# A change to a kernel

A Trainium2 kernel in raw Bass. Each change is traced through the code before it is run; then its result is given, and at the end why.

## The inputs

From the reference program:

~~~python
kernel_name = 'mk_conv_preact_d1_conv_nchw128_13a5b9'
~~~

The reference program's inputs, by name, type and shape:

~~~text
x: float32 [2, 128, 256, 256]
L0_conv_D: float32 [1, 128]
L0_conv_A_re0: float32 [128, 64]
L0_conv_A_im0: float32 [128, 64]
L0_conv_C_re0: float32 [2, 128, 64]
L0_conv_C_im0: float32 [2, 128, 64]
L0_conv_log_dt0: float32 [128]
L0_conv_A_re1: float32 [128, 64]
L0_conv_A_im1: float32 [128, 64]
L0_conv_C_re1: float32 [2, 128, 64]
L0_conv_C_im1: float32 [2, 128, 64]
L0_conv_log_dt1: float32 [128]
~~~

## The kernel

This version passes the check below. Parts that the changes do not touch are left out, as marked.

~~~python
import math
from contextlib import ExitStack
import concourse.bass as bass
from concourse import mybir
ALU = mybir.AluOpType
ACT = mybir.ActivationFunctionType
AX = mybir.AxisListType
F32 = mybir.dt.float32
F16 = mybir.dt.float16
I32 = mybir.dt.int32
P = 128
B, C, L = 2, 128, 256
N = 64
GC = 4
G = C // GC
UNITS = G * B
PAIRS = UNITS * 2
LOW, HIGH = 32, 8
ENT = LOW + HIGH
PART = 16
# ... lines 21 to 32 left out
Z_SCALE = 2.0 ** -15
# ... lines 34 to 37 left out
TWO_PI = 2.0 * math.pi
# ... lines 39 to 43 left out
SPLIT_LEAD = 3
# ... lines 45 to 49 left out
def conv_block(nc, x, D, params, coefs, out):
# ... lines 51 to 54 left out
    with ctx:
        def sb(name, shape, dt=F32, where=ctx):
            return where.enter_context(nc.sbuf_tensor(name, shape, dt))
        def pb(name, shape, where=ctx):
            return where.enter_context(nc.psum_tensor(name, shape, F32))
        def sem(name):
            return ctx.enter_context(nc.semaphore(name))
        x_sb = sb("x_sb", [P, 8, GC, 2 * L])
        W = sb("W", [P, 2, GC * 4, W_COLS], F16)
        d_bc = sb("d_bc", [P, C])
        y_bc = sb("y_bc", [P, C])
        ones = sb("ones", [P, P])
        eps_gn = sb("eps_gn", [P, 1])
        bst = sb("bst", [P, 2, 2, GC, 6])
        st = sb("st", [P, 2, 6])
        negm = sb("negm", [P, 2, 2])
        sq = sb("sq", [P, 2, 2])
# ... lines 72 to 76 left out
        t_coef = sb("t_coef", [P, 4, 2, 2, GC])
        turned = sb("turned", [P, 14, P])
        ident = sb("ident", [P, P])
# ... lines 80 to 83 left out
        ang = sb("ang", [P, 2, ENT * 2 * PART])
        osc = sb("osc", [P, 2, ENT * 2 * PART])
        g_a = sb("g_a", [P, 2, 2 * HIGH * 2 * PART])
        g_b = sb("g_b", [P, 2, 2 * HIGH * 2 * PART])
        krow = sb("krow", [P, 2 * HIGH, LOW])
        v16 = sb("v16", [P, 2, 2 * L], F16)
        l1 = sb("l1", [P, 1])
        rl1 = sb("rl1", [P, 1])
        l1_diag = sb("l1_diag", [P, P])
        y_half = sb("y_half", [P, PART])
        u_sb = sb("u_sb", [P, 4, 4, 2, P])
        xh = sb("xh", [P, 4, 4, 2, P], F16)
        xl = sb("xl", [P, 4, 4, 2, P], F16)
# ... lines 97 to 103 stand in the diff
        dt_pow = sb("dt_pow", [P, 2], where=gen)
        th = sb("th", [P, 2, 2 * N], where=gen)
        tau = sb("tau", [P, 2, 2 * N], where=gen)
        turns = sb("turns", [P, 2, 2 * N], where=gen)
        em = sb("em", [P, 2 * N], where=gen)
        ep = sb("ep", [P, 2 * N], where=gen)
        sin1 = sb("sin1", [P, 2 * N], where=gen)
# ... lines 111 to 131 stand in the diff
        gen_ps = pb("gen_ps", [P, 512])
        s_par = sem("modes_loaded")
        s_c = sem("coefficients_loaded")
        s_dbc = sem("d_broadcast")
        s_const = sem("constants_ready")
        s_dconst = sem("vector_constants_ready")
        s_v = sem("vector_chain")
        s_dt = sem("dt_ready")
        s_xz = sem("xz_ready")
        s_sqr = sem("squares_of_a_ready")
        s_tau = sem("tau_ready")
# ... lines 143 to 152 stand in the diff
        g_ang = sem("angles_ready")
        g_whole = sem("whole_turns_ready")
        g_frac = sem("fractions_ready")
        g_sine = sem("sines_ready")
        g_expo = sem("exponents_ready")
# ... lines 158 to 176 left out
        agg_done = sem("agg_done")
        stat_ps = sem("partition_sums_in_psum")
        negm_done = sem("negm_done")
        dev_done = sem("dev_done")
# ... lines 181 to 195 left out
        def x_pair(n):
            c = 2 * (n % 2)
            return x_sb[:, n // 2 % 8, c:c + 2, :]
# ... lines 199 to 201 left out
            return 2 * gg + 2 if gg < 2 else gg + 4
        def table(buf, c, i):
            return flat(buf, c, i).rearrange("p (e a h) -> p e a h", a=2, h=PART)
        def flat(buf, c, i):
            lo, hi = PIECES[i]
# ... lines 207 to 214 stand in the diff
            lo, hi = PIECES[i]
            rows = slice(2, 4) if i == 0 else slice(0, 2)
            return of_part(rows, c, hi - lo), per_entry(slice(0, HIGH) if i == 0 else slice(lo - HIGH, hi - HIGH))
        def exponent_operands(c, i):
            lo, hi = PIECES[i]
            return of_part(slice(4, 6), c, hi - lo), per_entry(
                slice(LOW, LOW + HIGH) if i == 0 else slice(lo - HIGH, hi - HIGH))
        def factor(c, kind, k):
            r = 6 + 4 * kind + 2 * k
            return of_part(slice(r, r + 2), c, HIGH)
        def g_of(buf, c):
            return buf[:, c % 2, :].rearrange("p (k e a h) -> p k e a h", k=2, e=HIGH, a=2)
        swapped = gen_ps[:, 0:HIGH * 2 * PART].rearrange("p (e a h) -> p e a h", e=HIGH, a=2)
        def timetable(j):
            for c in range(1, PARTS):
                at, r = (SECOND, j) if c == 1 else (LATER, j - THIRD_BEGINS - PART * (c - 2))
# ... lines 231 to 236 left out
        def _(sp):
            sp.dma_start(a_in[:, :], params).then_inc(s_par, 16)
            def load_x(U):
                sp.dma_start(x_sb[:, U % 8], x_v[U % 2, U // 2]).then_inc(x_loaded[U % 8], 16)
            def w_rows(g, first, last):
                return bass.AP(v_dram, (g * GC * 4 + first) * (2 * L),
                               [[2, P], [2 * L, last - first], [1, W_COLS]])
            def load_w(g):
                sp.dma_start(W[:, g % 2, :, :], w_rows(g, 0, GC * 4)).then_inc(w_loaded[g % 2], 16)
            def store_rows(c):
                sp.wait_ge(g_vhi, 2 * c + 2)
                sp.wait_ge(g_vlo, 2 * c + 2)
                for q in range(STRIPS):
                    ch = PART * c + PART // 2 * (q % 2)
                    sp.dma_start(v_dram.ap()[ch:ch + PART // 2, q // 2].rearrange("h l m -> h (l m)"),
                                 v16[32 * q:32 * q + PART // 2, :, :].rearrange("h l m -> h (l m)")).then_inc(g_vout, 16)
            sp.dma_start(c_in[:, :, :, :, :].rearrange("p i c a n -> p (i c a n)"), coefs).then_inc(s_c, 16)
# ... lines 254 to 267 left out
            for U in range(UNITS):
                if U + 8 < UNITS:
                    sp.wait_ge(u_done, 2 * U + 2)
                    sp.wait_ge(t_done, 2 * U + 2)
                    load_x(U + 8)
                if U:
                    sp.wait_ge(y_done, 4 * U)
                    sp.dma_start(out_v[(U - 1) % 2, (U - 1) // 2], t_sb[:, (U - 1) % 4, :, :]
                                 ).then_inc(stored[(U - 1) % 4], 16)
                if U == 6:
                    store_rows(1)
                if U % 8 == 6 and U > 6 and U // 8 + 1 < PARTS:
                    store_rows(U // 8 + 1)
                if U % 2 == 0 and U and U // 2 + 1 < G:
                    sp.wait_ge(s2_done, 4 * U)
                    if U % 8 == 6:
                        sp.wait_ge(g_vout, 16 * STRIPS * (U // 8 + 2))
                    load_w(U // 2 + 1)
            for c in (0, 2):
                sp.wait_ge(y_done, 2 * PAIRS - 2 + c)
# ... lines 288 to 291 left out
        def _(pool):
            pool.memset(ident[:, :], 0.0).then_inc(s_const, 1)
            pool.memset(ones[:, :], 1.0 / P).then_inc(s_const, 1)
# ... lines 295 to 297 left out
            pool.iota(steps[:, LOW:LOW + HIGH], pattern=[[LOW, HIGH]], base=0, channel_multiplier=0,
                      allow_small_or_imprecise_dtypes=True).then_inc(s_const, 1)
            pool.wait_ge(s_const, 5)
            pool.affine_select(out=ident[:, :], in_=ident[:, :], compare_op=ALU.not_equal, fill=1.0,
                               base=0, pattern=[[-1, P]], channel_multiplier=1).then_inc(s_const, 1)
# ... lines 303 to 328 stand in the diff
                m, r = negm[:, q, :], nw[:, q, 6:8]
                d = d_bc[:, GC * gg:GC * gg + GC].unsqueeze(1).to_broadcast([P, 2, GC])
                def wide(col):
                    return col.unsqueeze(2).to_broadcast([P, 2, GC])
                pool.wait_ge(rec_done, gg + 1)
# ... lines 334 to 337 left out
                pool.tensor_scalar(nw[:, q, 4:6], nw[:, q, 2:4], -0.5, 1.5, ALU.mult, ALU.add).then_inc(nw_done, 1)
# ... lines 339 to 343 left out
                pool.wait_ge(nw_done, gg * 6 + 6)
                pool.tensor_tensor(t_coef[:, gg % 4, 1, :, :], t_coef[:, gg % 4, 0, :, :], wide(m), ALU.mult
                                   ).then_inc(coef_done, 1)
                pool.wait_ge(coef_done, gg * 3 + 1)
                pool.tensor_scalar(t_coef[:, gg % 4, 0, :, :], t_coef[:, gg % 4, 0, :, :], 1.0, None, ALU.add
# ... lines 349 to 362 stand in the diff
                    ins = pool.tensor_scalar(t_sb[:, U % 4, c, :], x_sb[:, U % 8, c, :],
                                             t_coef[:, kk, 0, b, c:c + 1], t_coef[:, kk, 1, b, c:c + 1],
                                             ALU.mult, ALU.add)
                ins.then_inc(t_done, 1)
            def angles(c, i):
                pool.wait_ge(g_tab, 3 * c - 3)
                of, by = angle_operands(c, i)
                tt(table(ang, c, i), of, by, ALU.mult).then_inc(g_ang, 1)
            def exponents(c, i):
                pool.wait_ge(g_frac, 3 * c + i + 1)
                of, by = exponent_operands(c, i)
                tt(table(ang, c, i), of, by, ALU.mult).then_inc(g_expo, 1)
            def products(c, i):
                pool.wait_ge(g_mod, 3 * c + i + 1)
                pool.wait_ge(g_sine, 3 * c + i + 1)
                tt(flat(osc, c, i), flat(osc, c, i), flat(ang, c, i), ALU.mult).then_inc(g_tab, 1)
            def part_a(c, k):
                pool.wait_ge(g_tab, 3 * c + 1)
                pool.wait_ge(g_mode, c - 1)
                tt(g_of(g_a, c)[:, k], high(c), factor(c, 0, k), ALU.mult).then_inc(g_ga, 1)
            def part_sum(c, k):
                pool.wait_ge(g_gb, 2 * c + k + 1)
                pool.wait_ge(g_ga, 2 * c + k + 1)
                tt(g_of(g_a, c)[:, k], g_of(g_a, c)[:, k], g_of(g_b, c)[:, k], ALU.add).then_inc(g_sum, 1)
            def tables(j):
                for c, at, r in timetable(j):
# ... lines 389 to 391 left out
                        part_a(c, k)
                    for k in counted(at["sum"], r):
                        part_sum(c, k)
                    for i in counted(at["ang"], r):
                        angles(c, i)
# ... lines 397 to 424 stand in the diff
            act.activation(kw[:, 0, :], a_re, ACT.Square).then_inc(s_sqr, 1)
# ... lines 426 to 443 stand in the diff
                act.wait_ge(g_frac, 3 * c + i + 1)
                act.activation(flat(osc, c, i), flat(osc, c, i), ACT.Sin, bias=phase_2pi[:, 0:1],
                               scale=-TWO_PI).then_inc(g_sine, 1)
            def moduli(c, i):
                act.wait_ge(g_expo, 3 * c + i + 1)
                act.activation(flat(ang, c, i), flat(ang, c, i), ACT.Exp).then_inc(g_mod, 1)
            def root(gg):
                q = gg % 2
                ps = 8 * ((gg + 1) % 2)
                act.wait_ge(stat_ps, dev_count(gg))
                act.activation(ve[:, q, :], st_ps[:, ps + 4:ps + 6], ACT.Identity, bias=eps_gn[:, 0:1]
# ... lines 455 to 457 left out
            def deviation(gg):
                q = gg % 2
                means = st_ps[:, 8 * q:8 * q + 4].rearrange("p (u s) -> p u s", s=2)[:, :, 0]
                act.wait_ge(stat_ps, mean_count(gg))
                act.activation(negm[:, q, :], means, ACT.Copy, scale=-1.0).then_inc(negm_done, 1)
                act.wait_ge(negm_done, gg + 1)
                for u in range(2):
                    act.activation(sq[:, q, u:u + 1], st[:, q, 2 * u:2 * u + 1], ACT.Square,
                                   bias=negm[:, q, u:u + 1]).then_inc(dev_done, 1)
                act.wait_ge(dev_done, gg * 4 + 2)
                for u in range(2):
                    act.activation(st[:, 1 - q, 4 + u:5 + u], sq[:, q, u:u + 1], ACT.Identity,
                                   bias=st[:, q, 2 * u + 1:2 * u + 2]).then_inc(dev_done, 1)
            def split(n):
                if n >= PAIRS:
                    return
                kk, b = n // 4 % 4, n // 2 % 2
                act.wait_ge(coef_done, 3 * (n // 4) + 3)
                if n >= 4:
                    act.wait_ge(xl_done, n - 3)
                act.activation(u_sb[:, n % 4],
                               x_pair(n).rearrange("p c (s q t) -> p (c s) t q", s=2, t=2),
                               ACT.Identity, bias=u_coef[:, kk, 1, b:b + 1], scale=u_coef[:, kk, 0, b:b + 1]
                               ).then_inc(u_done, 1)
                act.wait_ge(u_done, n + 1)
                if n >= 4:
                    act.wait_ge(s1_done, n - 3)
                act.activation(xh[:, n % 4], u_sb[:, n % 4], ACT.Copy).then_inc(xh_done, 1)
            def z_hi(n):
                if n >= PAIRS:
# ... lines 488 to 491 left out
                act.activation(zh[:, n % 2], z_ps[:, n % 2].rearrange("p i (a r t) -> p (i a) t r", a=2, t=2)
                               [:, :, ::-1, ::-1], ACT.Copy, scale=Z_SCALE).then_inc(zh_done, 1)
            def tables(j):
                for c, at, r in timetable(j):
                    for i in counted(at["sine"], r):
# ... lines 497 to 535 stand in the diff
            deviation(1)
            for j in range(PAIRS):
                if j and j % 4 == 0 and j // 4 + 1 < G:
                    root(j // 4 + 1)
                split(j + SPLIT_LEAD)
# ... lines 541 to 543 left out
                if j == 2:
                    deviation(2)
                if j and j % 4 == 0 and j // 4 + 2 < G:
                    deviation(j // 4 + 2)
                tables(j)
        @block.tensor
# ... lines 550 to 560 stand in the diff
                pe.matmul(st_ps[:, 8 * q + 4:8 * q + 6], ones[:, :], st[:, q, 4:6], start=True, stop=True
# ... lines 562 to 568 stand in the diff
            def first_product(n):
                if n >= PAIRS:
                    return
                g = n // 4
# ... lines 573 to 581 left out
                for i in range(2):
                    row = 4 * (2 * (n % 2) + i)
                    for t in range(2):
                        n_mm = 0
                        for s in range(2):
                            for u, half in ((xh, 0), (xh, 1), (xl, 0)):
                                ins = pe.matmul(z_ps[:, n % 2, i, L * t:L * t + L], u[:, n % 4, 2 * i + s, t, :],
                                                W[:, g % 2, row + half, s:s + L], start=n_mm == 0, stop=n_mm == 5)
                                n_mm += 1
                ins.then_inc(s1_done, 1)
            def second_product(n):
# ... lines 593 to 596 left out
                for i in range(2):
                    row = 4 * (2 * (n % 2) + i) + 2
                    if n:
                        pe.wait_ge(y_done, 2 * n - 1 + i)
                    for s in range(2):
                        n_mm = 0
                        for t in range(2):
                            for z, half in ((zh, 0), (zh, 1), (zl, 0)):
                                ins = pe.matmul(y_ps[:, i, L * s:L * s + L], z[:, n % 2, 2 * i + t, s, :],
                                                W[:, w, row + half, t:t + L], start=n_mm == 0, stop=n_mm == 5)
                                n_mm += 1
# ... lines 608 to 614 stand in the diff
                pe.wait_ge(g_ybc, 2 * c)
                pe.matmul(gen_ps[:, 0:HIGH * 2 * PART], swap[:, :], flat(osc, c, 0), start=True, stop=True
                          ).then_inc(g_swap, 1)
            def mode_sums(c):
                half = PART // 2
                low = osc[:, c % 2, HIGH * 2 * PART:].rearrange("p (e a h) -> p e a h", a=2, h=PART)
                pe.wait_ge(g_tab, 3 * c + 3)
                pe.wait_ge(g_sum, 2 * c + 2)
                for h in range(half):
                    for q in range(STRIPS):
                        hh = half * (q % 2) + h
                        ins = pe.matmul(gen_ps[32 * q:32 * q + 32, 2 * HIGH * h:2 * HIGH * h + 2 * HIGH],
                                        low[:, :, q // 2, hh], g_of(g_a, c)[:, :, :, q // 2, hh], start=True, stop=True)
                ins.then_inc(g_mode, 1)
            def y_factor(c):
                pe.wait_ge(g_l1, 4 * c + 4)
                pe.matmul(gen_ps[:, 0:P], ones[:, :], l1_diag[:, :], start=True, stop=True).then_inc(g_yps, 1)
            def tables(j):
                for c, at, r in timetable(j):
                    if r == at["swap"]:
                        exchange(c)
                    if r == at["mode"]:
                        mode_sums(c)
# ... lines 638 to 668 stand in the diff
            for j in range(PAIRS):
                if j and j % 4 == 0 and j // 4 + 1 < G:
                    if j // 4 + 2 < G:
                        both_sums(j // 4 + 2)
                    else:
                        dev_sum(j // 4 + 1)
                first_product(j + 1)
                if j == 0:
                    dev_sum(1)
                tables(j)
                second_product(j)
                if j == 1:
                    mean_sum(2)
        @block.vector
        def _(dve):
            count = [0]
            def chain(ins):
                count[0] += 1
                ins.then_inc(s_v, 1)
                dve.wait_ge(s_v, count[0])
            def sums(n):
                if n >= PAIRS:
                    return
                U, q, u, c = n // 2, n // 4 % 2, n // 2 % 2, 2 * (n % 2)
                if c == 0:
                    dve.wait_ge(x_loaded[U % 8], 16 * (U // 8) + 16)
                for i in range(2):
                    dve.bn_stats(bst[:, q, u, c + i, :], x_sb[:, U % 8, c + i, :]).then_inc(bn_done, 1)
                if c == 2:
                    dve.wait_ge(bn_done, 2 * (n - 4) + 2)
                    dve.bn_aggr(st[:, q, 2 * u:2 * u + 2], bst[:, q, u].rearrange("p c s -> p (c s)")
                                ).then_inc(agg_done, 1)
            def root_reciprocal(gg):
                dve.wait_ge(sd_done, gg + 1)
                dve.reciprocal(r0[:, gg % 2, :], sd[:, gg % 2, :]).then_inc(rec_done, 1)
            def z_lo(n):
# ... lines 705 to 709 left out
                for s in range(2):
                    ins = dve.scalar_tensor_tensor(zl[:, k, :, s, :], z_v[:, :, 1 - s, ::-1], Z_SCALE,
                                                   zh[:, k, :, s, :], ALU.mult, ALU.subtract)
                ins.then_inc(zl_done, 1)
            def results(n):
                U, ch = n // 2, GC * (n // 4) + 2 * (n % 2)
                dve.wait_ge(t_done, n + 1)
                if n % PART == 0:
                    dve.wait_ge(g_ybc, 2 * (n // PART) + 2)
                for i in range(2):
# ... lines 720 to 722 left out
                    dve.scalar_tensor_tensor(t_v, y_v, y_bc[:, ch + i:ch + i + 1], t_v,
                                             ALU.mult, ALU.add).then_inc(y_done, 1)
            def whole_turns(c, i):
                dve.wait_ge(g_ang, 3 * c + i + 1)
                if c:
                    dve.wait_ge(g_mode, c - 1)
                dve.tensor_scalar(flat(osc, c, i), flat(ang, c, i), phase[:, 0:1], MAGIC, ALU.add, ALU.add
                                  ).then_inc(g_whole, 1)
            def fractions(c, i):
                dve.wait_ge(g_whole, 3 * c + i + 1)
                dve.scalar_tensor_tensor(flat(osc, c, i), flat(osc, c, i), MAGIC, flat(ang, c, i),
                                         ALU.subtract, ALU.subtract).then_inc(g_frac, 1)
# ... lines 735 to 737 left out
            def rows_out(c):
# ... lines 739 to 742 left out
                dve.tensor_reduce(l1[:, :], krow[:, :, :], AX.XY, ALU.add, apply_absolute_value=True).then_inc(g_l1, 1)
            forward = krow[:, 0:HIGH, :].rearrange("p m b -> p (m b)")[:, ::-1]
            backward = krow[:, HIGH:, :].rearrange("p m b -> p (m b)")
            def rows_high(c):
# ... lines 747 to 750 left out
                dve.reciprocal(rl1[:, :], l1[:, :]).then_inc(g_l1, 1)
# ... lines 752 to 756 left out
            def rows_low(c):
                for d, k in enumerate((forward, backward)):
                    dve.wait_ge(g_vhi, 2 * c + d + 1)
                    dve.scalar_tensor_tensor(v16[:, 1, L * d:L * d + L], k, rl1[:, 0:1], v16[:, 0, L * d:L * d + L],
                                             ALU.mult, ALU.subtract).then_inc(g_vlo, 1)
                dve.tensor_scalar(l1_diag[:, :], ident[:, :], l1[:, 0:1], None, ALU.mult
                                  ).then_inc(g_l1, 1)
            def y_scales(c):
                both_axes = gen_ps[:, 0:P].rearrange("p (a e h) -> p a e h", a=2, e=2)[:, :, :, 0:PART // 2]
                half = y_half[:, :].rearrange("p (e h) -> p e h", e=2)
# ... lines 767 to 788 left out
            w0, w1, w2 = (wk[:, i, :] for i in range(3))
            dve.memset(phase[0:N, :], 0.25).then_inc(s_dconst, 1)
            dve.memset(phase[N:P, :], 0.0).then_inc(s_dconst, 1)
            dve.memset(phase_2pi[0:N, :], 0.5 * math.pi).then_inc(s_dconst, 1)
            dve.memset(phase_2pi[N:P, :], 0.0).then_inc(s_dconst, 1)
            dve.memset(gen_ps[:, :], 0.0).then_inc(s_dconst, 1)
            def clamp(r, src):
                chain(dve.tensor_scalar(r, src, -87.0, 88.0, ALU.max, ALU.min))
            def exponent(k, r):
                chain(dve.tensor_scalar(k, r, 1.0 / math.log(2.0), MAGIC, ALU.mult, ALU.add))
                chain(dve.tensor_scalar(k, k, MAGIC, None, ALU.subtract))
            def remainder(k, r, part):
                chain(dve.scalar_tensor_tensor(r, k, -part, r, ALU.mult, ALU.add))
            def two_to(power, k):
                chain(dve.tensor_scalar(power.bitcast(I32), k, 127.0, float(2 ** 23), ALU.add, ALU.mult))
            def horner(res, r, f):
                if f == 5040.0:
                    ins = dve.tensor_scalar(res, r, 1.0 / f, None, ALU.mult)
                else:
                    ins = dve.scalar_tensor_tensor(res, res, 1.0 / f, r, ALU.add, ALU.mult)
                count[0] += 1
                ins.then_inc(s_v, 1)
            def horner_ready():
                dve.wait_ge(s_v, count[0])
            dve.wait_ge(s_par, 16)
            dk, dr = wk[:, 0, 0:2], wk[:, 1, 0:2]
            clamp(dr, ldt)
            exponent(dk, dr)
            remainder(dk, dr, LN2_HI)
            remainder(dk, dr, LN2_LO)
            two_to(dt_pow[:, :], dk)
            for f in (5040.0, 720.0, 120.0, 24.0, 6.0, 2.0, 1.0):
                horner(dt[:, :], dr, f)
                horner_ready()
            dve.scalar_tensor_tensor(dt[:, :], dt[:, :], 1.0, dt_pow[:, :], ALU.add, ALU.mult).then_inc(s_dt, 1)
            dve.wait_ge(s_dt, 1)
            for a in range(2):
                cols = slice(a * N, a * N + N)
                dve.tensor_scalar(th[:, 0, cols], a_im[:, cols], dt[:, a:a + 1], None, ALU.mult)
                ins = dve.tensor_scalar(th[:, 1, cols], a_im[:, cols], dt[:, a:a + 1], float(LOW), ALU.mult, ALU.mult)
            chain(ins)
            chain(dve.tensor_scalar(turns[:, :, :], th[:, :, :], 1.0 / TWO_PI, MAGIC, ALU.mult, ALU.add))
            chain(dve.tensor_scalar(turns[:, :, :], turns[:, :, :], MAGIC, None, ALU.subtract))
            chain(dve.scalar_tensor_tensor(tau[:, :, :], turns[:, :, :], -TP1, th[:, :, :], ALU.mult, ALU.add))
# ... lines 833 to 840 stand in the diff
            def exponents(i):
# ... lines 842 to 911 stand in the diff
                dve.wait_ge(g_gb, k + 1)
                dve.tensor_tensor(g_of(g_a, 0)[:, k], g_of(g_a, 0)[:, k], g_of(g_b, 0)[:, k], ALU.add).then_inc(g_sum, 1)
            rows_out(0)
            root_reciprocal(0)
# ... lines 916 to 920 left out
            for i in range(3):
                whole_turns(1, i)
            for i in range(3):
                fractions(1, i)
# ... lines 925 to 927 left out
            for j in range(PAIRS):
# ... lines 929 to 961 left out
~~~

## The check

Each version is built for the chip and then run in the instruction-level simulator with its race detector on. The run must end, and the outputs must be finite and agree with the reference within bounds. A version can fail by a data race, a semaphore race, a deadlock, NaN or inf, wrong values, a read of memory that it has not written, or a refusal by the build. The simulator fills memory that was never written with NaN and refuses most reads of bytes that still belong to an earlier tile.

## Change 1, to the kernel above

~~~diff
--- before.py
+++ after.py
@@ -97,7 +97,7 @@
         zh = sb("zh", [P, 2, 4, 2, P], F16)
         zl = sb("zl", [P, 2, 4, 2, P], F16)
         gen = ExitStack()
-        srcs = sb("srcs", [P, 14, N], where=gen)
+        srcs = sb("srcs", [P, 14, 2, N], where=gen)
         a_in = sb("a_in", [P, 4 * N + 2], where=gen)
         c_in = sb("c_in", [P, 2, 2, 2, N], where=gen)
         dt = sb("dt", [P, 2], where=gen)
@@ -111,21 +111,22 @@
         sinh = sb("sinh", [P, 2 * N], where=gen)
         sinh2 = sb("sinh2", [P, 2 * N], where=gen)
         wk = sb("wk", [P, 3, 2 * N], where=gen)
-        kw = sb("kw", [P, 6, 2 * N], where=gen)
-        kc = sb("kc", [P, 6, 2, 2 * N], where=gen)
+        kw = sb("kw", [P, 12, 2 * N], where=gen)
+        kc = sb("kc", [P, 4, 2, 2 * N], where=gen)
+        xz = sb("xz", [P, 2 * N], where=gen)
+        tau_in = sb("tau_in", [P, 2 * N], where=gen)
         gen.close()
         t_sb = sb("t_sb", [P, 4, GC, 2 * L])
         a_re = a_in[:, 0:2 * N]
         a_im = a_in[:, 2 * N:4 * N]
         ldt = a_in[:, 4 * N:4 * N + 2]
-        xz = srcs[:, 4:6, :].rearrange("p a n -> p (a n)")
         genp = ExitStack()
-        p_turn = pb("p_turn", [N, 2, 512], where=genp)
-        p_kturn = pb("p_kturn", [N, 2, 512], where=genp)
+        p_turn = pb("p_turn", [P, 2, 512], where=genp)
+        p_kturn = pb("p_kturn", [P, 2, 512], where=genp)
         genp.close()
         z_ps = pb("z_ps", [P, 2, 2, 512])
         genq = ExitStack()
-        p_first = pb("p_first", [N, 14, PART], where=genq)
+        p_first = pb("p_first", [P, 2, 512], where=genq)
         genq.close()
         y_ps = pb("y_ps", [P, 2, 512])
         st_ps = pb("st_ps", [P, 512])
@@ -143,10 +144,11 @@
         s_k = sem("pool_mode_chain")
         s_sin = sem("mode_sines_ready")
         s_ksrc = sem("k_sources_ready")
+        s_kdup = sem("k_sources_doubled")
         s_turn = sem("turned_in_psum")
         s_turned = sem("turned_in_sbuf")
         s_first = sem("first_turned_in_psum")
-        s_firsted = sem("first_turned_in_sbuf")
+        s_firsted = sem("first_k_imaginary_in_sbuf")
         s_kturn = sem("k_turned_in_psum")
         s_kturned = sem("k_turned_in_sbuf")
         s_as = sem("scalar_statistics_chain")
@@ -207,8 +209,12 @@
             return buf[:, c % 2, lo * 2 * PART:hi * 2 * PART]
         def high(c):
             return table(osc, c, 0)
+        def first_rows(rows):
+            bank, r = (0, rows.start) if rows.start < 6 else (1, rows.start - 6)
+            return p_first[:, bank, PART * r:PART * r + 2 * PART].rearrange("p (a h) -> p a h", a=2)
         def of_part(rows, c, e):
-            return turned[:, rows, PART * c:PART * c + PART].unsqueeze(1).to_broadcast([P, e, 2, PART])
+            of = turned[:, rows, PART * c:PART * c + PART] if c or rows.start >= 10 else first_rows(rows)
+            return of.unsqueeze(1).to_broadcast([P, e, 2, PART])
         def per_entry(cols):
             return steps[:, cols].unsqueeze(2).unsqueeze(3).to_broadcast([P, cols.stop - cols.start, 2, PART])
         def angle_operands(c, i):
@@ -303,26 +309,10 @@
             pool.wait_ge(s_const, 6)
             pool.tensor_copy(swap[:, 0:N], ident[:, N:P]).then_inc(s_const, 1)
             pool.tensor_copy(swap[:, N:P], ident[:, 0:N]).then_inc(s_const, 1)
-            count = [0]
-            def after(*instructions):
-                for ins in instructions:
-                    ins.then_inc(s_k, 1)
-                count[0] += len(instructions)
-                pool.wait_ge(s_k, count[0])
             def tt(out, a, b, op):
                 return pool.tensor_tensor(out, a, b, op)
-            k = [kw[:, i, :] for i in range(6)]
-            c_re = c_in[:, 0].rearrange("p c a n -> p c (a n)")
-            c_im = c_in[:, 1].rearrange("p c a n -> p c (a n)")
-            def both(row):
-                return row.unsqueeze(1).to_broadcast([P, 2, 2 * N])
             pool.wait_ge(s_sqr, 2)
-            after(tt(k[2], k[0], k[1], ALU.add))
-            pool.wait_ge(s_tau, 1)
-            pool.wait_ge(s_c, 16)
-            after(tt(kc[:, 0], c_re, both(a_re), ALU.mult), tt(kc[:, 1], c_im, both(a_im), ALU.mult),
-                  tt(kc[:, 2], c_re, both(a_im), ALU.mult), tt(kc[:, 3], c_im, both(a_re), ALU.mult))
-            after(tt(kc[:, 4], kc[:, 0], kc[:, 1], ALU.add), tt(kc[:, 5], kc[:, 2], kc[:, 3], ALU.subtract))
+            pool.tensor_tensor(kw[:, 2, :], kw[:, 0, :], kw[:, 1, :], ALU.add).then_inc(s_k, 1)
             pool.wait_ge(s_dbc, 16)
             def newton(gg):
                 q = gg % 2
@@ -349,14 +339,17 @@
                                    ).then_inc(coef_done, 1)
                 pool.tensor_scalar(u_coef[:, gg % 4, :, :], nw[:, q, 6:10].rearrange("p (c u) -> p c u", c=2),
                                    U_SCALE, None, ALU.mult).then_inc(coef_done, 1)
-            def split(n):
+            def low(n):
                 if n >= PAIRS:
                     return
-                U, kk, b = n // 2, n // 4 % 4, n // 2 % 2
                 pool.wait_ge(xh_done, n + 1)
                 if n >= 4:
                     pool.wait_ge(s1_done, n - 3)
                 pool.tensor_tensor(xl[:, n % 4], u_sb[:, n % 4], xh[:, n % 4], ALU.subtract).then_inc(xl_done, 1)
+            def residual(n):
+                if n >= PAIRS:
+                    return
+                U, kk, b = n // 2, n // 4 % 4, n // 2 % 2
                 if U >= 4:
                     pool.wait_ge(stored[U % 4], 16 * (U // 4))
                 for c in (2 * (n % 2), 2 * (n % 2) + 1):
@@ -397,28 +390,34 @@
                     for i in counted(at["expo"], r):
                         exponents(c, i)
             newton(0)
-            pool.wait_ge(s_turned, 4)
+            pool.wait_ge(s_turned, 2)
             for i in range(3):
                 angles(1, i)
+            low(0)
+            low(1)
             pool.wait_ge(s_kturn, 1)
-            for n in range(3):
-                split(n)
+            residual(0)
+            low(2)
+            residual(1)
+            residual(2)
             newton(1)
             for j in range(PAIRS):
                 if j and j % 4 == 0 and j // 4 + 1 < G:
                     newton(j // 4 + 1)
-                split(j + SPLIT_LEAD)
+                low(j + SPLIT_LEAD)
+                residual(j + SPLIT_LEAD)
                 tables(j)
         @block.scalar
         def _(act):
             junk = u_sb[:, 0:2].rearrange("p k c t q -> p (k c t q)")
             def unit_mean(U):
                 act.wait_ge(x_loaded[U], 16)
-                act.wait_ge(s_as, 2 * U)
-                act.activation(junk, x_sb[:, U].rearrange("p c w -> p (c w)"), ACT.Copy, scale=-1.0 / (GC * 2 * L),
-                               accum_out=negm[:, 0, U:U + 1]).then_inc(s_as, 1)
+                if U:
+                    act.wait_ge(s_as, U)
+                act.activation(junk, x_sb[:, U].rearrange("p c w -> p (c w)"), ACT.Copy, scale=1.0 / (GC * 2 * L),
+                               accum_out=st[:, 0, 2 * U:2 * U + 1]).then_inc(s_as, 1)
             def unit_squares(U):
-                act.wait_ge(s_as, 2 * U + 1)
+                act.wait_ge(s_as, U + 2)
                 act.activation(junk, x_sb[:, U].rearrange("p c w -> p (c w)"), ACT.Square,
                                bias=negm[:, 0, U:U + 1], accum_out=sq[:, 0, U:U + 1]).then_inc(s_as, 1)
             act.wait_ge(s_par, 16)
@@ -426,18 +425,17 @@
             act.activation(kw[:, 1, :], a_im, ACT.Square).then_inc(s_sqr, 1)
             act.wait_ge(s_dt, 1)
             for a in range(2):
-                act.activation(srcs[:, 4 + a, :], a_re[:, a * N:a * N + N], ACT.Copy, scale=dt[:, a:a + 1]
+                act.activation(xz[:, a * N:a * N + N], a_re[:, a * N:a * N + N], ACT.Copy, scale=dt[:, a:a + 1]
                                ).then_inc(s_xz, 1)
+            for half in range(2):
+                for a in range(2):
+                    act.activation(srcs[:, 4 + a, half, :], a_re[:, a * N:a * N + N], ACT.Copy, scale=dt[:, a:a + 1]
+                                   ).then_inc(s_xz, 1)
             unit_mean(0)
-            act.wait_ge(s_first, 1)
-            for half in range(2):
-                act.activation(turned[N * half:N * half + N, 0:6, 0:PART], p_first[:, 0:6, :], ACT.Copy
-                               ).then_inc(s_firsted, 1)
+            unit_mean(1)
             act.wait_ge(s_tau, 1)
-            act.activation(sin1[:, :], srcs[:, 0:2, :].rearrange("p a n -> p (a n)"), ACT.Sin, scale=TWO_PI
-                           ).then_inc(s_sin, 1)
-            act.activation(sinh[:, :], srcs[:, 0:2, :].rearrange("p a n -> p (a n)"), ACT.Sin, scale=math.pi
-                           ).then_inc(s_sin, 1)
+            act.activation(sin1[:, :], tau_in[:, :], ACT.Sin, scale=TWO_PI).then_inc(s_sin, 1)
+            act.activation(sinh[:, :], tau_in[:, :], ACT.Sin, scale=math.pi).then_inc(s_sin, 1)
             act.wait_ge(s_sin, 2)
             act.activation(sinh2[:, :], sinh[:, :], ACT.Square).then_inc(s_sin, 1)
             def sines(c, i):
@@ -497,39 +495,40 @@
                         sines(c, i)
                     for i in counted(at["mod"], r):
                         moduli(c, i)
-            def turned_rows(rows, cols, src, done):
-                for half in range(2):
-                    act.activation(turned[N * half:N * half + N, rows, cols], src, ACT.Copy,
-                                   scale=-1.0 if half and rows.start == 6 else 1.0).then_inc(done, 1)
+            def turned_rows(first, last, src, done):
+                act.activation(turned[:, first:last, PART:P], src[:, 0:(last - first) * P].rearrange(
+                    "p (r h) -> p r h", h=P)[:, :, PART:P], ACT.Copy).then_inc(done, 1)
+            def doubled(kind):
+                act.wait_ge(s_ksrc, kind + 1)
+                rows = slice(6 + 4 * kind, 10 + 4 * kind)
+                act.activation(srcs[:, rows, 1, :], srcs[:, rows, 0, :], ACT.Copy, scale=1.0 if kind else -1.0
+                               ).then_inc(s_kdup, 1)
+            act.wait_ge(stat_ps, 1)
+            act.activation(negm[:, 0, :], st_ps[:, 0:4].rearrange("p (u s) -> p u s", s=2)[:, :, 0], ACT.Copy,
+                           scale=-1.0).then_inc(negm_done, 1)
+            act.wait_ge(negm_done, 1)
+            unit_squares(0)
             act.wait_ge(s_dconst, 4)
             for i in range(3):
                 sines(0, i)
-            unit_squares(0)
             for i in range(3):
                 moduli(0, i)
-            unit_mean(1)
             unit_squares(1)
             act.wait_ge(s_as, 4)
-            act.activation(st[:, 0, 0:4].rearrange("p (u s) -> p u s", s=2)[:, :, 0], negm[:, 0, :], ACT.Copy,
-                           scale=-1.0).then_inc(agg_done, 1)
-            act.activation(st[:, 0, 0:4].rearrange("p (u s) -> p u s", s=2)[:, :, 1], sq[:, 0, :], ACT.Copy,
-                           scale=1.0 / (GC * 2 * L)).then_inc(agg_done, 1)
+            act.activation(st[:, 1, 4:6], sq[:, 0, :], ACT.Copy, scale=1.0 / (GC * 2 * L)).then_inc(dev_done, 4)
+            for kind in range(2):
+                doubled(kind)
             act.wait_ge(s_first, 2)
-            for kind in range(2):
-                rows = slice(6 + 4 * kind, 10 + 4 * kind)
-                turned_rows(rows, slice(0, PART), p_first[:, rows, :], s_firsted)
-            deviation(0)
+            act.activation(turned[:, 10:14, 0:PART], p_first[:, 1, 4 * PART:8 * PART].rearrange("p (r h) -> p r h", h=PART),
+                           ACT.Copy).then_inc(s_firsted, 1)
             root(0)
             act.wait_ge(s_turn, 1)
-            turned_rows(slice(0, 4), slice(PART, P), p_turn[:, 0, :].rearrange("p (r h) -> p r h", h=P)[:, :, PART:P],
-                        s_turned)
-            turned_rows(slice(4, 6), slice(PART, P), p_turn[:, 1, 0:256].rearrange("p (r h) -> p r h", h=P)[:, :, PART:P],
-                        s_turned)
-            split(0)
+            turned_rows(0, 4, p_turn[:, 0], s_turned)
+            turned_rows(4, 6, p_turn[:, 1], s_turned)
             act.wait_ge(s_kturn, 1)
             for kind in range(2):
-                turned_rows(slice(6 + 4 * kind, 10 + 4 * kind), slice(PART, P),
-                            p_kturn[:, kind, :].rearrange("p (r h) -> p r h", h=P)[:, :, PART:P], s_kturned)
+                turned_rows(6 + 4 * kind, 10 + 4 * kind, p_kturn[:, kind], s_kturned)
+            split(0)
             split(1)
             z_hi(0)
             split(2)
@@ -550,11 +549,14 @@
         def _(pe):
             def mean_sum(gg):
                 q = gg % 2
-                pe.wait_ge(agg_done, gg * 2 + 2)
                 if gg:
+                    pe.wait_ge(agg_done, gg * 2)
                     pe.wait_ge(ve_done, gg)
-                pe.matmul(st_ps[:, 8 * q:8 * q + 4], ones[:, :], st[:, q, 0:4], start=True, stop=True
-                          ).then_inc(stat_ps, 1)
+                else:
+                    pe.wait_ge(s_as, 2)
+                out, src = (t.rearrange("p (u s) -> p u s", s=2)[:, :, 0:2 if gg else 1]
+                            for t in (st_ps[:, 8 * q:8 * q + 4], st[:, q, 0:4]))
+                pe.matmul(out, ones[:, :], src, start=True, stop=True).then_inc(stat_ps, 1)
             def dev_sum(gg):
                 q = (gg + 1) % 2
                 pe.wait_ge(dev_done, gg * 4 + 4)
@@ -562,7 +564,7 @@
                           ).then_inc(stat_ps, 1)
             def both_sums(gg):
                 q = gg % 2
-                pe.wait_ge(agg_done, gg * 2 + 2)
+                pe.wait_ge(agg_done, gg * 2)
                 pe.wait_ge(dev_done, gg * 4)
                 pe.matmul(st_ps[:, 8 * q:8 * q + 6], ones[:, :], st[:, q, :], start=True, stop=True
                           ).then_inc(stat_ps, 1)
@@ -608,7 +610,7 @@
                     ins.then_inc(s2_done, 1)
             def keep_clock_up(n):
                 for _ in range(n):
-                    pe.matmul(y_ps[:, 1, :], ident[:, :], turned[:, 0:4, :].rearrange("p r h -> p (r h)"),
+                    pe.matmul(y_ps[:, 1, 0:2 * P], ident[:, :], turned[:, 0:2, :].rearrange("p r h -> p (r h)"),
                               start=True, stop=True)
             def exchange(c):
                 pe.wait_ge(g_tab, 3 * c + 1)
@@ -638,31 +640,36 @@
                     if r == at["y"]:
                         y_factor(c)
             def turn_first(r):
-                return pe.transpose(p_first[:, r, :], srcs[0:PART, r, :], ident[0:PART, 0:PART])
+                bank, k = (0, r) if r < 6 else (1, r - 6)
+                return pe.transpose(p_first[:, bank, PART * k:PART * k + PART],
+                                    srcs[0:PART, r].rearrange("p d n -> p (d n)"), ident[0:PART, 0:PART])
             def turn(dst, r):
-                return pe.transpose(dst, srcs[:, r, :], ident[:, :])
+                return pe.transpose(dst, srcs[:, r].rearrange("p d n -> p (d n)"), ident[:, :])
             pe.wait_ge(s_const, 8)
-            pe.wait_ge(s_xz, 2)
-            pe.wait_ge(s_tau, 1)
-            for r in range(6):
+            pe.wait_ge(s_tau, 2)
+            for r in range(4):
+                turn_first(r)
+            pe.wait_ge(s_xz, 6)
+            for r in range(4, 6):
                 ins = turn_first(r)
             ins.then_inc(s_first, 1)
             for r in range(6):
                 ins = turn(p_turn[:, r // 4, 128 * (r % 4):128 * (r % 4) + 128], r)
             ins.then_inc(s_turn, 1)
+            mean_sum(0)
+            exchange(0)
+            dev_sum(0)
             pe.wait_ge(s_ksrc, 2)
+            pe.wait_ge(s_kdup, 2)
             for r in range(6, 14):
                 ins = turn_first(r)
             ins.then_inc(s_first, 1)
-            exchange(0)
-            mean_sum(0)
-            dev_sum(0)
             mode_sums(0)
             for r in range(8):
                 ins = turn(p_kturn[:, r // 4, 128 * (r % 4):128 * (r % 4) + 128], 6 + r)
             ins.then_inc(s_kturn, 1)
             y_factor(0)
-            pe.wait_ge(s_turned, 4)
+            pe.wait_ge(s_turned, 2)
             keep_clock_up(3)
             first_product(0)
             mean_sum(1)
@@ -833,8 +840,9 @@
             chain(dve.scalar_tensor_tensor(tau[:, :, :], turns[:, :, :], -TP2, tau[:, :, :], ALU.mult, ALU.add))
             chain(dve.scalar_tensor_tensor(tau[:, :, :], turns[:, :, :], -TP3, tau[:, :, :], ALU.mult, ALU.add))
             chain(dve.tensor_scalar(tau[:, :, :], tau[:, :, :], 1.0 / TWO_PI, -0.5, ALU.mult, ALU.max))
-            dve.tensor_scalar(srcs[:, 0:4, :].rearrange("p r n -> p (r n)"), tau[:, :, :].rearrange("p l n -> p (l n)"),
-                              0.5, None, ALU.min).then_inc(s_tau, 1)
+            halves = tau[:, :, :].rearrange("p l (a n) -> p (l a) n", a=2).unsqueeze(2).to_broadcast([P, 4, 2, N])
+            dve.tensor_scalar(srcs[:, 0:4], halves, 0.5, None, ALU.min).then_inc(s_tau, 1)
+            dve.tensor_scalar(tau_in[:, :], tau[:, 0, :], 0.5, None, ALU.min).then_inc(s_tau, 1)
             def angles(i):
                 of, by = angle_operands(0, i)
                 dve.tensor_tensor(table(ang, 0, i), of, by, ALU.mult).then_inc(g_ang, 1)
@@ -842,70 +850,79 @@
                 of, by = exponent_operands(0, i)
                 dve.wait_ge(g_frac, i + 1)
                 dve.tensor_tensor(table(ang, 0, i), of, by, ALU.mult).then_inc(g_expo, 1)
-            rden = kw[:, 2, :]
-            dve.wait_ge(s_xz, 2)
-            clamp(w1, xz)
-            exponent(w0, w1)
-            dve.wait_ge(s_firsted, 2)
+            rden = kw[:, 3, :]
+            b_re, b_im, e_re, e_im = (kw[:, i, :] for i in range(4, 8))
+            f_re, f_im, p0, p1 = (kw[:, i, :] for i in range(8, 12))
+            dve.wait_ge(s_k, 1)
+            chain(dve.reciprocal(rden, kw[:, 2, :]))
+            dve.wait_ge(s_first, 1)
             dve.wait_ge(s_const, 5)
             dve.wait_ge(s_dconst, 2)
             angles(0)
             angles(1)
+            angles(2)
+            whole_turns(0, 0)
+            dve.wait_ge(s_xz, 2)
+            clamp(w1, xz[:, :])
+            whole_turns(0, 1)
+            fractions(0, 0)
+            exponent(w0, w1)
+            whole_turns(0, 2)
+            fractions(0, 1)
             remainder(w0, w1, LN2_HI)
-            whole_turns(0, 0)
-            angles(2)
+            fractions(0, 2)
             remainder(w0, w1, LN2_LO)
-            fractions(0, 0)
-            whole_turns(0, 1)
+            exponents(0)
             horner(em[:, :], w1, 5040.0)
-            whole_turns(0, 2)
+            dve.scalar_tensor_tensor(b_re, a_re, 2.0, rden, ALU.mult, ALU.mult)
             horner_ready()
             horner(em[:, :], w1, 720.0)
-            fractions(0, 1)
+            exponents(1)
             horner_ready()
             horner(em[:, :], w1, 120.0)
-            fractions(0, 2)
-            horner_ready()
+            chain(dve.scalar_tensor_tensor(b_im, a_im, 2.0, rden, ALU.mult, ALU.mult))
             horner(em[:, :], w1, 24.0)
-            exponents(0)
+            exponents(2)
             horner_ready()
             horner(em[:, :], w1, 6.0)
-            exponents(1)
             horner_ready()
             horner(em[:, :], w1, 2.0)
-            exponents(2)
+            two_to(w2, w0)
+            horner(em[:, :], w1, 1.0)
             horner_ready()
-            horner(em[:, :], w1, 1.0)
-            two_to(w2, w0)
             chain(dve.tensor_tensor(em[:, :], em[:, :], w2, ALU.mult))
-            dve.wait_ge(s_k, 1)
-            dve.reciprocal(rden, rden)
             dve.tensor_tensor(ep[:, :], em[:, :], w2, ALU.add)
             chain(dve.scalar_tensor_tensor(em[:, :], w2, -1.0, em[:, :], ALU.add, ALU.add))
-            k4, k5 = kw[:, 4, :], kw[:, 5, :]
             def both(row):
                 return row.unsqueeze(1).to_broadcast([P, 2, 2 * N])
             dve.wait_ge(s_sin, 3)
-            dve.scalar_tensor_tensor(k4, sinh2[:, :], -2.0, ep[:, :], ALU.mult, ALU.mult)
-            chain(dve.tensor_tensor(k5, ep[:, :], sin1[:, :], ALU.mult))
-            dve.tensor_tensor(k4, k4, em[:, :], ALU.add)
-            chain(dve.scalar_tensor_tensor(k5, k5, 2.0, rden, ALU.mult, ALU.mult))
-            dve.wait_ge(s_k, 7)
-            chain(dve.scalar_tensor_tensor(k4, k4, 2.0, rden, ALU.mult, ALU.mult))
-            dve.tensor_tensor(kc[:, 1], kc[:, 5], both(k5), ALU.mult)
-            dve.tensor_tensor(kc[:, 3], kc[:, 4], both(k5), ALU.mult)
-            dve.tensor_tensor(kc[:, 0], kc[:, 4], both(k4), ALU.mult)
-            chain(dve.tensor_tensor(kc[:, 2], kc[:, 5], both(k4), ALU.mult))
+            dve.scalar_tensor_tensor(e_re, sinh2[:, :], -2.0, ep[:, :], ALU.mult, ALU.mult)
+            chain(dve.tensor_tensor(e_im, ep[:, :], sin1[:, :], ALU.mult))
+            dve.tensor_tensor(p1, e_im, b_im, ALU.mult)
+            chain(dve.tensor_tensor(e_re, e_re, em[:, :], ALU.add))
+            dve.tensor_tensor(p0, e_re, b_re, ALU.mult)
+            dve.tensor_tensor(f_im, e_im, b_re, ALU.mult)
+            chain(dve.tensor_tensor(w0, e_re, b_im, ALU.mult))
+            dve.tensor_tensor(f_re, p0, p1, ALU.add)
+            chain(dve.tensor_tensor(f_im, f_im, w0, ALU.subtract))
+            dve.wait_ge(s_c, 16)
+            c_re = c_in[:, 0].rearrange("p c a n -> p c (a n)")
+            c_im = c_in[:, 1].rearrange("p c a n -> p c (a n)")
+            dve.tensor_tensor(kc[:, 0], c_re, both(f_re), ALU.mult)
+            chain(dve.tensor_tensor(kc[:, 1], c_im, both(f_im), ALU.mult))
+            dve.tensor_tensor(kc[:, 2], c_re, both(f_im), ALU.mult)
             part = [kc[:, i].rearrange("p c (a n) -> p (c a) n", a=2) for i in range(4)]
-            dve.tensor_tensor(srcs[:, 6:10, :], part[0], part[1], ALU.add).then_inc(s_ksrc, 1)
-            dve.tensor_tensor(srcs[:, 10:14, :], part[2], part[3], ALU.subtract).then_inc(s_ksrc, 1)
+            dve.tensor_tensor(srcs[:, 6:10, 0, :], part[0], part[1], ALU.subtract).then_inc(s_ksrc, 1)
+            chain(dve.tensor_tensor(kc[:, 3], c_im, both(f_re), ALU.mult))
+            dve.tensor_tensor(srcs[:, 10:14, 0, :], part[2], part[3], ALU.add).then_inc(s_ksrc, 1)
             for i in range(3):
                 dve.wait_ge(g_mod, i + 1)
                 dve.tensor_tensor(flat(osc, 0, i), flat(osc, 0, i), flat(ang, 0, i), ALU.mult).then_inc(g_tab, 1)
-            dve.wait_ge(s_firsted, 6)
+            dve.wait_ge(s_first, 2)
             dve.wait_ge(g_tab, 1)
             for k in range(2):
                 dve.tensor_tensor(g_of(g_a, 0)[:, k], high(0), factor(0, 0, k), ALU.mult).then_inc(g_ga, 1)
+            dve.wait_ge(s_firsted, 1)
             part_b(0, 0)
             part_b(0, 1)
             for k in range(2):
~~~

### Trace

1. Inventory, in diff order.
 - `srcs` gains a doubled axis, 14·2·64 fp32. `kw` goes to 12 rows, `kc` to 4, and `xz` and `tau_in` are new. `p_turn`, `p_kturn` and `p_first` become 128 partitions wide, and `p_first` takes two banks.
 - `s_kdup` is new; `s_firsted` changes meaning.
 - `of_part` reads `p_first` for part 0 in rows below 10.
 - Pool drops the k products, and `split` becomes `low` plus `residual`.
 - ACT: means for both units, copies into `srcs`, a mean taken from `st_ps`, `dev_done` +4, `doubled`, and `turned_rows` for columns 16..127 only.
 - PE: new waits, order and transposes; `keep_clock_up` reads `turned[:, 0:2, :]`.
 - DVE: tau writes, reordered part 0, new products b, e, f.

2. Space. The gen region in bytes is srcs 7168, a_in 1032, c_in 2048, dt and dt_pow 16, th/tau/turns 3072, em/ep/sin1/sinh/sinh2 2560, wk 1536, kw 6144, kc 4096, xz and tau_in 1024. The total is 28696, below the 32768 of `t_sb`, which overlays it. PSUM: z_ps 4 banks, y_ps 2, st_ps 1, gen_ps 1, so 8. `p_first` covers the two y_ps banks.

3. Can `residual(0)` overwrite live gen bytes? Pool waits `s_kturn, 1`. PE gives it after `s_ksrc` 2 and `s_kdup` 2 and after all its own `srcs` reads. DVE's last gen access is the write of `srcs[:, 10:14, 0, :]`, which gives `s_ksrc`. `low(0)` and `low(1)` run earlier but write only `xl`. That ordering holds.

4. Statistics. `unit_mean(0)` and `(1)` bring `s_as` to 2; the squares wait for 2 and then 3; ACT waits for 4. PE `mean_sum(0)` waits `s_as` 2 and writes st_ps columns 0 and 2, which ACT reads after `stat_ps` 1. `negm_done` becomes 1, so `deviation(1)` waiting for 2 still fits. `st[:, 1, 4:6]` feeds `dev_sum(0)` (q = 1, columns 12:14), where `root(0)` reads. `dev_done` +4 stands in for the four former increments. The Trainium skill's overview page says that compute semaphores step by 1; whether the builder refuses a 4 is not shown, so this stays a small risk. `agg_done` loses two increments, and its waits drop by two.

5. Deadlock. PE needs `s_tau` 2 and `s_xz` 6, both early. `exchange(0)` needs `g_tab` 1, which DVE gives before its wait on `s_first` 2. ACT `doubled` needs `s_ksrc`, which needs `s_sin` 3 and `s_c`, both available. PE `dev_sum(0)` needs ACT work placed before `doubled`. `mode_sums(0)` needs DVE sums, which need `s_firsted` 1 from ACT after `s_first` 2. No cycle appears in the printed lines.

6. Operands. `angles` and `exponents` of part 0 take one PSUM input with `steps` in SBUF. `factor(0, 0, k)` reads `p_first` bank 1 with `osc` in SBUF. The products of `swapped` use rows from 10 up, which still come from `turned`, so two PSUM inputs are avoided. Pool uses `of_part` only for c ≥ 1, so it reads no PSUM.

7. Does ACT meet DVE in `p_first` bank 1? ACT copies `p_first[:, 1, 4 * PART:8 * PART]` after `s_first` 2, and DVE reads rows 6..9 of that bank after the same value and `g_tab` 1. Nothing orders these two reads. The Trainium skill's PSUM page counts reads by two engines of one bank and quadrant as a collision. They share no bytes and neither writes; whether the simulator's detector reports a read pair is not shown. Kept as a possible fault.

8. Who writes `turned[:, 0:6, 0:16]` now? The old ACT lines `turned[N * half:N * half + N, 0:6, 0:PART]` are removed. Of the new writes, `turned_rows` targets `turned[:, first:last, PART:P]`, and the single first-part copy targets `turned[:, 10:14, 0:PART]`. Part 0 consumers read `p_first`, so they are safe. One reader remains: `pe.matmul(y_ps[:, 1, 0:2 * P], ident[:, :], turned[:, 0:2, :].rearrange(...))`. It takes all 128 columns of rows 0 and 1, so moving columns 0..15 and 128..143 are bytes that no printed line writes. `turned` is allocated in `ctx`, outside gen, so no earlier gen tensor fills it. The untouched, unprinted lines had no need to write it.

9. Is that matmul executed? Yes: `keep_clock_up(3)` follows `y_factor(0)` and `pe.wait_ge(s_turned, 2)`. The wait covers columns 16..127 alone. The result lands in the second y_ps bank and is overwritten later by `start` matmuls, so outputs would not carry it, but the read of the NaN filling is certain on every schedule.

10. Values of the k sources. Old: kc4 = c_re·a_re + c_im·a_im, kc5 = c_re·a_im − c_im·a_re, and rows 10:14 = kc5·k4 − kc4·k5. New: f_re = e_re·b_re + e_im·b_im, f_im = e_im·b_re − e_re·b_im, and rows 10:14 = c_re·f_im + c_im·f_re. Test with c = 1, a = 1+i, e = i: 2·rden = 1, so k4 = 0, k5 = 1. Old real 1, old imaginary 0·1 − 1·1 = −1. New b = (1, 1), f = (1, 1), real 1, imaginary +1.

11. Does another line restore that sign? `doubled` uses `1.0 if kind else -1.0` for the second half, matching the old −1 for rows 6:10 only. The copies to `turned` have scale 1, and `part_sum` stays an add. `part_b` is left out but untouched. The printed lines therefore flip the imaginary part of the kernel coefficients, a second fault that would give finite wrong values at the final comparison.

12. Forecast. Space, semaphore counts and the overlay should hold. The first certain fault on the run is the `keep_clock_up` read of unwritten `turned` columns, before any output is compared. If the simulator let that NaN pass unread in y_ps, the flipped sign of step 10 would fail the comparison. The unordered bank reads of step 7 are only possible. A read of never-written memory is expected first.

Verdict before the run: it reads memory that it has not written, or goes out of bounds (chance of passing: 8 in 100).

### Result

The version failed with a data race.

~~~text
RaceCondition: Single-core race (core 0)
READ(tau_in) without proper synchronization with prior op WRITE(tau_in) which is DVE instruction #31, but this READ is only synchronized with DVE instructions through #30.
Prior Instruction I-10984 : DVE TensorScalarPtr out=[dt.float32@tau_in_set:[[128, 128], [1, 128]]] in=[dt.float32@tau_set:[[256, 128], [1, 128]], 0.5] op0=AluOpType.min reverse0=False op1=AluOpType.bypass reverse1=False apply_transpose=False is_tensor_scalar_addr=False is_scalar_tensor_tensor=False is_tensor_tensor_scan=False negate_second_output=False  update:S[tau_ready]++1
Current Instruction I-2024 : ACT Activation wait:S[tau_ready]>=1 out=[dt.float32@sin1_set:[[128, 128], [1, 128]]] in=[dt.float32@tau_in_set:[[128, 128], [1, 128]], 0, 6.283185307179586, 0] func=ActivationFunctionType.Sin  update:S[mode_sines_ready]++1
~~~

## Trying a fix

`S[tau_ready]` is `s_tau`. DVE raises it to 1 with the write of `srcs[:, 0:4]` and to 2 with the write of `tau_in`, DVE instruction #31. The ACT sine I-2024 waits for `>=1`, so only the DVE instructions through #30 are covered. The change moved the sines to `tau_in` but kept `act.wait_ge(s_tau, 1)`. The repair needs a count of 2 there; PE already waits for 2, and the second sine follows the same ACT wait.

Steps 8 and 10 hold and are mended too: the clock matmul takes columns `PART:P` only, and `f_im` is negated, with ADD and SUBTRACT exchanged in the k sources. For step 7, `s_firsted` is waited for before the `factor(0, 0, k)` reads, so the two engines read the bank in turn.

~~~diff
--- before.py
+++ after.py
@@ -434,5 +434,5 @@
             unit_mean(0)
             unit_mean(1)
-            act.wait_ge(s_tau, 1)
+            act.wait_ge(s_tau, 2)
             act.activation(sin1[:, :], tau_in[:, :], ACT.Sin, scale=TWO_PI).then_inc(s_sin, 1)
             act.activation(sinh[:, :], tau_in[:, :], ACT.Sin, scale=math.pi).then_inc(s_sin, 1)
@@ -611,5 +611,5 @@
             def keep_clock_up(n):
                 for _ in range(n):
-                    pe.matmul(y_ps[:, 1, 0:2 * P], ident[:, :], turned[:, 0:2, :].rearrange("p r h -> p (r h)"),
+                    pe.matmul(y_ps[:, 1, 0:2 * (P - PART)], ident[:, :], turned[:, 0:2, PART:P],
                               start=True, stop=True)
             def exchange(c):
@@ -905,5 +905,5 @@
             chain(dve.tensor_tensor(w0, e_re, b_im, ALU.mult))
             dve.tensor_tensor(f_re, p0, p1, ALU.add)
-            chain(dve.tensor_tensor(f_im, f_im, w0, ALU.subtract))
+            chain(dve.tensor_tensor(f_im, w0, f_im, ALU.subtract))
             dve.wait_ge(s_c, 16)
             c_re = c_in[:, 0].rearrange("p c a n -> p c (a n)")
@@ -913,15 +913,15 @@
             dve.tensor_tensor(kc[:, 2], c_re, both(f_im), ALU.mult)
             part = [kc[:, i].rearrange("p c (a n) -> p (c a) n", a=2) for i in range(4)]
-            dve.tensor_tensor(srcs[:, 6:10, 0, :], part[0], part[1], ALU.subtract).then_inc(s_ksrc, 1)
+            dve.tensor_tensor(srcs[:, 6:10, 0, :], part[0], part[1], ALU.add).then_inc(s_ksrc, 1)
             chain(dve.tensor_tensor(kc[:, 3], c_im, both(f_re), ALU.mult))
-            dve.tensor_tensor(srcs[:, 10:14, 0, :], part[2], part[3], ALU.add).then_inc(s_ksrc, 1)
+            dve.tensor_tensor(srcs[:, 10:14, 0, :], part[2], part[3], ALU.subtract).then_inc(s_ksrc, 1)
             for i in range(3):
                 dve.wait_ge(g_mod, i + 1)
                 dve.tensor_tensor(flat(osc, 0, i), flat(osc, 0, i), flat(ang, 0, i), ALU.mult).then_inc(g_tab, 1)
             dve.wait_ge(s_first, 2)
+            dve.wait_ge(s_firsted, 1)
             dve.wait_ge(g_tab, 1)
             for k in range(2):
                 dve.tensor_tensor(g_of(g_a, 0)[:, k], high(0), factor(0, 0, k), ALU.mult).then_inc(g_ga, 1)
-            dve.wait_ge(s_firsted, 1)
             part_b(0, 0)
             part_b(0, 1)
~~~

Both DVE increments now precede the sines. DVE gives them before any wait on ACT's sines, so no cycle arises. The clock matmul has 224 columns on both sides, all written. The new signs reproduce the old sources, real 1 and imaginary −1 in the trace's test case. The moved wait depends on ACT work that does not wait for these DVE products. Left-out waits on `s_kturned`, if there are any, could deadlock, as its total fell from 4 to 2, and `dev_done` steps by 4. Chance of passing: 66 in 100.

The patched version passed the check.

The run passed, so the sines' wait of 2 cures the reported race. It does not prove the clock, sign or `s_firsted` edits, which no run tested alone; nor was the patched version run on a chip. The moved `s_firsted` wait gives up the overlap of ACT's copy with DVE's factor products. The forecast's worry over left-out `s_kturned` waits was a guess, and no deadlock came.

## Why change 1 failed

A wait on an engine's increment does not cover a write that the engine issues after it. This follows from the code and the message. Before the change a wait of 1 was enough: ACT read `srcs[:, 0:2, :]`, written by the only instruction that incremented `s_tau`.

The Trainium skill's overview says that engines run in parallel and synchronize only through semaphores. A chip is therefore exposed too: ACT may read `tau_in` before or during its write, giving wrong sines. Not run on a chip.

The trace in hindsight. Step 5 fell short. It noted "PE needs `s_tau` 2" but tested only for deadlock, and did not mention ACT's wait on the same semaphore. Step 1 had listed `tau_in` as new, yet no step asked which value of `s_tau` covers its write. Step 12 was false where it said that the semaphore counts should hold. The run also stopped at this race before the `keep_clock_up` read, so step 12 ranked wrongly. Step 3 is false in one detail: `low(0)` and `low(1)` stand before Pool's wait on `s_kturn` but do not run before that semaphore is raised. They wait for `xh_done`, which `split` gives on ACT only after `act.wait_ge(s_kturn, 1)`. Its conclusion about `residual(0)` is not affected.

Step 7 found a pair of reads in one PSUM bank and weighed it lightly for a chip. By the page that the step cites, the pair is a collision even on disjoint columns. Whether the check would have reported the pair is not shown: the first run stopped earlier, and the patched version orders the two reads.

The unwritten columns of step 8 and the sign flip of step 10 hold by the printed code. Neither was reached in the failing run, and the patched version mends both, so what the check would have said of either is not shown.

To carry over. When a change adds an increment to an existing semaphore or moves a reader to another buffer, check each wait that guards a read against the count reached once the last write that the read needs has completed.
